# A change to a kernel

A Trainium2 kernel in Tile for eight cores. Each change is traced through the code before it is run; then its result is given, and at the end why.

## The inputs

From the reference program:

~~~python
kernel_name = 'mk_adaln_d1_jaxref_r8_bed3bb'
_drawn_inputs = setup_float32
def setup_float32(seed: int=0):
    np.random.seed(seed)
    _w = jnp.asarray
    def _L0_attn_setup():
        import math
        import jax, jax.numpy as jnp
        import numpy as np
        B, S, D, H = (2, 256, 128, 16)
        HD = D // H
        key = jax.random.key(0)
        k1, k2, k3 = jax.random.split(key, 3)
        h = jax.random.normal(k1, (B, S, D), dtype=jnp.float32)
        Wqvk = jax.random.normal(k2, (D, 3 * D), dtype=jnp.float32) * (1.0 / math.sqrt(D))
        Wo = jax.random.normal(k3, (D, D), dtype=jnp.float32) * (1.0 / math.sqrt(D))
        return {'h': h, 'Wqvk': Wqvk, 'Wo': Wo}
    _L0_attn_in = _L0_attn_setup()
    def _L0_ffn_setup():
        import jax, jax.numpy as jnp
        import numpy as np
        B, S, D = (2, 256, 128)
        E, H, K = (8, 704, 2)
        N_RESERVED = 4
        key = jax.random.key(0)
        ks = jax.random.split(key, 5)
        scale = 0.02
        x = jax.random.normal(ks[0], (B, S, D), dtype=jnp.float32)
        gate_w = jax.random.normal(ks[1], (E, D), dtype=jnp.float32) * scale
        w1 = jax.random.normal(ks[2], (E, D, H), dtype=jnp.float32) * scale
        w3 = jax.random.normal(ks[3], (E, D, H), dtype=jnp.float32) * scale
        w2 = jax.random.normal(ks[4], (E, H, D), dtype=jnp.float32) * scale
        return {'x': x, 'gate_w': gate_w, 'w1': w1, 'w2': w2, 'w3': w3}
    _L0_ffn_in = _L0_ffn_setup()
    _L0_c = _w((lambda *s: np.random.randn(*s).astype(np.float32) * 0.05)(8, 128))
    _L0_wmod = _w((lambda *s: np.random.randn(*s).astype(np.float32) * 0.05)(128, 6 * 128) * 128 ** (-0.5))
    _d = {'L0_attn_h': _L0_attn_in['h'], 'L0_attn_Wqvk': _L0_attn_in['Wqvk'], 'L0_attn_Wo': _L0_attn_in['Wo'], 'L0_ffn_gate_w': _L0_ffn_in['gate_w'], 'L0_ffn_w1': _L0_ffn_in['w1'], 'L0_ffn_w2': _L0_ffn_in['w2'], 'L0_ffn_w3': _L0_ffn_in['w3'], 'L0_c': _L0_c, 'L0_wmod': _L0_wmod}
    _x0 = _d['L0_attn_h']
    _d['L0_attn_h'] = jax.random.normal(jax.random.fold_in(jax.random.key(0), 1), (8, 256, 128), dtype=_x0.dtype)
    del _x0
    return _d
def setup_float32(seed=0):
    import zlib
    import numpy as np
    out = dict(_drawn_inputs(seed))
    spreads = {}
    factors = {'L0_ffn_gate_w': 8.0, 'L0_ffn_w1': 8.0, 'L0_ffn_w2': 8.0, 'L0_ffn_w3': 8.0}
    for name, (base, spread) in spreads.items():
        noise = np.random.default_rng([zlib.crc32(name.encode()), seed]).standard_normal(out[name].shape)
        drawn = base * np.exp(spread * noise) if base else spread * noise
        out[name] = jnp.asarray(drawn.astype(out[name].dtype))
    for name, factor in factors.items():
        out[name] = (out[name] * factor).astype(out[name].dtype)
    return out
def setup_inputs():
    return {k: jnp.asarray(v).astype(jnp.bfloat16) for k, v in setup_float32(0).items()}
~~~

## The kernel

This version passes the check below.

~~~python
from contextlib import ExitStack
import numpy as np
from concourse import mybir, bass
CORES = ("core_a", "core_b", "hbm")
BF = mybir.dt.bfloat16
F32 = mybir.dt.float32
ALU = mybir.AluOpType
ACTF = mybir.ActivationFunctionType
X = mybir.AxisListType.X
E, H, NCH = 4, 704, 22
SCALE = 128.0 ** -0.5
def input_shard_spec():
    return {"L0_attn_h": (CORES, None, None), "L0_c": (CORES, None)}
def bc(ap, axis, n):
    ap = ap.unsqueeze(axis)
    shape = list(ap.shape)
    shape[axis] = n
    return ap.to_broadcast(shape)
def kernel(tc, ins, outs):
    nc = tc.nc
    out = outs[0]
    x, Wqvk, Wo = ins["L0_attn_h"], ins["L0_attn_Wqvk"], ins["L0_attn_Wo"]
    gw, w1, w2, w3 = ins["L0_ffn_gate_w"], ins["L0_ffn_w1"], ins["L0_ffn_w2"], ins["L0_ffn_w3"]
    c, wmod = ins["L0_c"], ins["L0_wmod"]
    V, S, G, T = nc.vector, nc.scalar, nc.gpsimd, nc.tensor
    with tc.sbuf_pool(name="sb", bufs=1) as sb, tc.psum_pool(name="ps", bufs=1) as ps, ExitStack() as ctx:
        _n = [0]
        ps2 = [None]
        ctx1 = ctx.enter_context(ExitStack())
        ctx2 = ctx.enter_context(ExitStack())
        def t_(shape, dt=BF, name=None):
            return sb.tile(shape, dt, name=name)
        def tmp(shape, dt=F32):
            _n[0] += 1
            return sb.tile(shape, dt, name=f"tmp{_n[0]}")
        def p_(tag, shape, dt=F32, pool=None):
            _n[0] += 1
            pool = ps if tag in ("sA", "sB") else ps2[0]
            if pool is None:
                pool = ps2[0] = ctx2.enter_context(tc.psum_pool(name="ps2", bufs=1))
            return pool.tile(shape, dt, name=f"ps{_n[0]}", tag=tag, bufs=1)
        xs = t_([128, 2, 128], BF, "xs")
        ccol = t_([128, 1], BF, "ccol")
        wm = t_([128, 768], BF, "wm")
        wq = t_([128, 384], BF, "wq")
        wo = t_([128, 128], BF, "wo")
        gwb = t_([128, 4], BF, "gwb")
        w1s = t_([128, E, H], BF, "w1s")
        w3s = t_([128, E, H], BF, "w3s")
        w2s = t_([128, NCH, 128], BF, "w2s")
        every = [t_([128, 8, 128], BF, f"every{i}") for i in range(2)]
        idb = t_([128, 128], BF, "idb")
        idf = tmp([128, 128])
        msk = t_([128, 128], BF, "msk")
        wqm = t_([128, 4, 128], BF, "wqm")
        vaug = t_([128, 2, 16, 9], BF, "vaug")
        half = tmp([128, 1])
        w2g = t_([128, NCH + 2, 128], BF, "w2g")
        w1f = w1s[:].rearrange("p e h -> p (e h)")
        w3f = w3s[:].rearrange("p e h -> p (e h)")
        ET = mybir.EngineType
        with tc.manual_schedule(engines={ET.PE, ET.DVE, ET.Activation, ET.Pool, ET.SP}), \
                tc.collective(replica_groups=[list(range(8))], shared_outs=[every[0][:], every[1][:]], sems=2) as cc:
            nc.sync.dma_start(out=xs[:], in_=x[0].rearrange("(t p) d -> p t d", p=128))
            nc.scalar.dma_start(out=ccol[:], in_=c.rearrange("o d -> d o"))
            nc.sync.dma_start(out=wm[:], in_=wmod[:, :])
            nc.sync.dma_start(out=wq[:], in_=Wqvk[:, :])
            nc.sync.dma_start(out=w1s[:], in_=w1[0:4].rearrange("e d h -> d e h"))
            nc.sync.dma_start(out=w3s[:], in_=w3[0:4].rearrange("e d h -> d e h"))
            nc.sync.dma_start(out=wo[:], in_=Wo[:, :])
            nc.sync.dma_start(out=gwb[:], in_=gw[0:4, :].rearrange("e d -> d e"))
            w2v = w2[0:4].rearrange("e h d -> (e h) d").rearrange("(c p) d -> p c d", p=128)
            nc.sync.dma_start(out=w2s[:, 0:11, :], in_=w2v[:, 0:11, :])
            nc.sync.dma_start(out=w2s[:, 11:22, :], in_=w2v[:, 11:22, :])
            S.preload_act_table_set("exp_and_others")
            zt = t_([128, 512], BF, "zt")
            V.memset(zt[:], 0.0)
            V.memset(idb[:], 1.0)
            V.memset(msk[:], 0.0)
            V.memset(half[:], -0.5)
            sts = [tmp([128, 9]) for _ in range(4)]
            for st in sts:
                V.memset(st[:, 6:8], 0.0)
                V.memset(st[:, 8:9], 128 * 1e-5)
            for e in range(E):
                V.memset(w2g[0:64, 6 * e, :] if e % 2 else w2g[64:128, 6 * e + 5, :], 0.0)
            V.memset(wqm[:], 0.0)
            V.memset(vaug[:, :, :, 8:9], 1.0)
            G.affine_select(idb[:], idb[:], [[1, 128]], ALU.is_equal, 0.0, base=0, channel_multiplier=-1)
            G.affine_select(msk[:], msk[:], [[1, 128]], ALU.is_ge, -1.0e30, base=0, channel_multiplier=-1)
            G.tensor_copy(idf[:], idb[:])
            def ln_stats(k, src):
                mv, rs = tmp([128, 2]), tmp([128, 1])
                V.bn_stats(sts[k][:, 0:6], src)
                V.bn_aggr(mv[:], sts[k][:])
                G.tensor_tensor(rs[:], mv[:, 1:2], half[:], ALU.pow)
                return mv, rs
            def premask(s_p):
                for gg in range(2):
                    T.matmul(s_p[:, gg, :], lhsT=idb[:], rhs=bc(msk[:], 1, 4), start=True, stop=False)
            def warm(ap, n=1):
                for _ in range(n):
                    T.matmul(ap, lhsT=zt[:, 0:128], rhs=zt[:], start=True, stop=True)
            sA, sB = p_("sA", [128, 2, 512]), p_("sB", [128, 2, 512])
            warm(sA[:, 0, :], 3)
            premask(sA)
            premask(sB)
            ps1 = ctx1.enter_context(tc.psum_pool(name="ps1", bufs=1))
            def b_(k, shape, dt=F32):
                _n[0] += 1
                return ps1.tile(shape, dt, name=f"b{_n[0]}", tag=f"b{k}", bufs=1)
            ln1 = [None, None]
            ln1[0] = ln_stats(0, xs[:, 0, :])
            th, sc = tmp([128, 1]), tmp([128, 1])
            S.activation(th[:], ccol[:], ACTF.Tanh, scale=0.5)
            V.scalar_tensor_tensor(sc[:], th[:], 1.0, ccol[:], ALU.add, ALU.mult)
            s3 = t_([128, 3], BF, "s3")
            r1, r2 = tmp([128, 1]), tmp([128, 1])
            st1, mv1, rs1 = sts[1], tmp([128, 2]), tmp([128, 1])
            V.bn_stats(st1[:, 0:6], xs[:, 1, :])
            V.tensor_copy(s3[:, 0:1], sc[:])
            V.bn_aggr(mv1[:], st1[:])
            V.tensor_tensor(r1[:], sc[:], s3[:, 0:1], ALU.subtract)
            G.tensor_tensor(rs1[:], mv1[:, 1:2], half[:], ALU.pow)
            ln1[1] = (mv1, rs1)
            mcol_p = b_(1, [128, 4])
            wrm = b_(4, [128, 512])
            for k, j in enumerate((1, 4, 0, 3)):
                T.matmul(mcol_p[:, k:k + 1], lhsT=wm[:, j * 128:(j + 1) * 128], rhs=s3[:, 0:1], start=True, stop=True)
            for j in range(4):
                S.copy(wqm[:].rearrange("p j (g jj e) -> p j g jj e", g=4, jj=4)[:, j, :, j, :],
                       wq[:, 0:128].rearrange("p (g jj e) -> p g jj e", g=4, jj=4)[:, :, j, :])
            mcol = tmp([128, 4])
            CA, CB, SA, SB = (mcol[:, k:k + 1] for k in range(4))
            hT, kT, qm, xns, hps = [], [], [], [], []
            for i in range(2):
                xns.append(t_([128, 128], BF, f"xn{i}"))
                hps.append(b_(2 + i, [128, 128], BF))
                hT.append(t_([128, 128], BF, f"hT{i}"))
                qm.append(t_([128, 4, 128], BF, f"qm{i}"))
                kT.append(t_([128, 128], BF, f"kT{i}"))
            def xnorm(i):
                mv, rs = ln1[i]
                V.tensor_scalar(xns[i][:], xs[:, i, :], mv[:, 0:1], rs[:], ALU.subtract, ALU.mult)
                T.transpose(hps[i][:], xns[i][:], idb[:])
            warm(wrm[:], 1)
            xnorm(0)
            warm(wrm[:], 1)
            V.tensor_scalar(mcol[:, 0:2], mcol_p[:, 0:2], 0.5, 1.0, ALU.mult, ALU.add)
            V.tensor_scalar(mcol[:, 2:4], mcol_p[:, 2:4], 0.5, None, ALU.mult)
            V.tensor_copy(s3[:, 1:2], r1[:])
            xnorm(1)
            V.tensor_tensor(r2[:], r1[:], s3[:, 1:2], ALU.subtract)
            V.tensor_scalar(hT[0][:], hps[0][:], CA, SA, ALU.mult, ALU.add)
            S.activation(hT[1][:], hps[1][:], ACTF.Identity, scale=CA, bias=SA)
            V.tensor_copy(s3[:, 2:3], r2[:])
            k0 = b_(1, [128, 128])
            T.matmul(k0[:], lhsT=wq[:, 256:384], rhs=hT[0][:], start=True, stop=True)
            qa = b_(2, [128, 256])
            for j in range(2):
                T.matmul(qa[:, j * 128:(j + 1) * 128], lhsT=wqm[:, j, :], rhs=hT[0][:], start=True, stop=True)
            qb = b_(3, [128, 256])
            for j in range(2):
                T.matmul(qb[:, j * 128:(j + 1) * 128], lhsT=wqm[:, j + 2, :], rhs=hT[0][:], start=True, stop=True)
            k1 = b_(1, [128, 128])
            T.matmul(k1[:], lhsT=wq[:, 256:384], rhs=hT[1][:], start=True, stop=True)
            v0 = b_(4, [128, 128])
            T.matmul(v0[:], lhsT=hT[0][:], rhs=wq[:, 128:256], start=True, stop=True)
            S.copy(kT[0][:], k0[:])
            V.tensor_copy(qm[0][:, 0:2, :].rearrange("p j s -> p (j s)"), qa[:])
            S.copy(qm[0][:, 2:4, :].rearrange("p j s -> p (j s)"), qb[:])
            q1 = b_(2, [128, 512])
            for j in range(4):
                T.matmul(q1[:, j * 128:(j + 1) * 128], lhsT=wqm[:, j, :], rhs=hT[1][:], start=True, stop=True)
            V.tensor_copy(kT[1][:], k1[:])
            V.tensor_copy(qm[1][:].rearrange("p j s -> p (j s)"), q1[:])
            V.tensor_copy(vaug[:, 0, :, 0:8], v0[:].rearrange("p (h e) -> p h e", e=8))
            P = {}
            def score_mm(s_p, i, tt, gp, masked):
                for gg in range(2):
                    g = 2 * gp + gg
                    T.matmul(s_p[:, gg, :], lhsT=kT[tt][32 * g:32 * g + 32, :],
                             rhs=qm[i][32 * g:32 * g + 32].rearrange("p j s -> p (j s)"), start=not masked, stop=True)
            def expo(s_p, i, tt, gp):
                pt = t_([128, 8, 128], BF, f"P{i}{tt}{gp}")
                S.activation(pt[:].rearrange("p h s -> p (h s)"), s_p[:].rearrange("p a b -> p (a b)"), ACTF.Exp, scale=SCALE)
                P[(i, tt, gp)] = pt
            def av(o_p, i, gp):
                tts = [0] if i == 0 else [1, 0]
                for k in range(8):
                    h = 8 * gp + k
                    for n, tt in enumerate(tts):
                        T.matmul(o_p[:, h, :], lhsT=P[(i, tt, gp)][:, k, :], rhs=vaug[:, tt, h, :],
                                 start=(n == 0), stop=(n == len(tts) - 1))
            rds, flags = {}, {}
            ons, oTs, x2, lns, xn2s, h2, h2f, cws = {}, {}, {}, {}, {}, {}, {}, {}
            def normalize(i, o_p):
                on = t_([128, 16, 8], BF, f"on{i}")
                rd = tmp([128, 16])
                V.reciprocal(rd[:], o_p[:, :, 8])
                rds[i] = rd
                V.tensor_tensor(on[:], o_p[:, :, 0:8], bc(rd[:], 2, 8), ALU.mult)
                ons[i] = on
            def mid_t(i):
                oT_p = p_("m", [128, 128], BF)
                T.transpose(oT_p[:], ons[i][:].rearrange("p h e -> p (h e)"), idb[:])
                oT = t_([128, 128], BF, f"oT{i}")
                V.tensor_copy(oT[:], oT_p[:])
                oTs[i] = oT
            def mid_wo(i):
                wo_p = p_("m", [128, 128])
                T.matmul(wo_p[:], lhsT=oTs[i][:], rhs=wog[:], start=True, stop=True)
                x2[i] = tmp([128, 128])
                V.tensor_tensor(x2[i][:], wo_p[:], xs[:, i, :], ALU.add)
            def mid_ln(i):
                lns[i] = ln_stats(2 + i, x2[i][:])
            def mid_xn(i):
                mv, rs = lns[i]
                xn2s[i] = tmp([128, 128])
                V.tensor_scalar(xn2s[i][:], x2[i][:], mv[:, 0:1], rs[:], ALU.subtract, ALU.mult)
            def mid_h(i):
                hp = p_("m", [128, 128])
                T.transpose(hp[:], xn2s[i][:], idf[:])
                h2[i] = t_([128, 128], BF, f"h2{i}")
                V.tensor_scalar(h2[i][:], hp[:], CB, SB, ALU.mult, ALU.add)
                h2f[i] = tmp([128, 128])
                S.activation(h2f[i][:], hp[:], ACTF.Identity, scale=CB, bias=SB)
            gst = {}
            def gate(i, stage):
                if stage == 0:
                    lg_p = p_("m", [128, 4])
                    T.matmul(lg_p[:], lhsT=h2f[i][:], rhs=gwT[:], start=True, stop=True)
                    lg = lgs[i]
                    V.tensor_copy(lg[:, 0:4], lg_p[:])
                    gst[i] = [tmp([128, 8]), tmp([128, 1]), tmp([128, 4]), tmp([128, 4]), tmp([128, 4])]
                    cws[i] = tmp([128, 4])
                    return
                m8, hs, dl, th_, mk = gst[i]
                lg = lgs[i]
                if stage == 1:
                    V.max(m8[:], lg[:])
                elif stage == 2:
                    V.tensor_tensor(hs[:], m8[:, 0:1], m8[:, 1:2], ALU.add)
                    V.tensor_scalar(mk[:], lg[:, 0:4], m8[:, 1:2], 0.5, ALU.is_ge, ALU.mult)
                elif stage == 5:
                    S.activation(th_[:], dl[:], ACTF.Tanh, scale=0.5)
                elif stage == 3:
                    V.scalar_tensor_tensor(dl[:], lg[:, 0:4], 2.0, hs[:].to_broadcast([128, 4]), ALU.mult, ALU.subtract)
                elif stage == 4:
                    V.scalar_tensor_tensor(cws[i][:], th_[:], 1.0, mk[:], ALU.add, ALU.mult)
            def check(i):
                rd, top, ne, bad = rds[i], tmp([128, 16]), tmp([128, 16]), tmp([128, 1])
                V.tensor_scalar(top[:], rd[:], 1.0e30, None, ALU.min)
                V.scalar_tensor_tensor(ne[:], rd[:], 1.0e-30, top[:], ALU.max, ALU.not_equal, accum_out=bad[:])
                cnt = p_("m", [1, 1])
                T.matmul(cnt[:], lhsT=bad[:], rhs=onef[:], start=True, stop=True)
                fi = t_([1, 1], mybir.dt.int32, f"flag{i}")
                V.tensor_scalar(fi[:], cnt[:], 0.5, None, ALU.is_gt)
                flags[i] = fi
            def exact(i):
                T_, nh = 128 * (i + 1), 4 // (i + 1)
                oall = tmp([128, 16, 9])
                S.preload_act_table_set("exp_and_others")
                for h0 in range(0, 16, nh):
                    g = h0 // 4
                    s_p = p_("o", [128, nh, T_])
                    for k in range(nh):
                        j = (h0 + k) % 4
                        for tt in range(i + 1):
                            dst = s_p[:, k, tt * 128:(tt + 1) * 128]
                            if tt == i:
                                T.matmul(dst, lhsT=msk[:], rhs=idb[:], start=True, stop=False)
                            T.matmul(dst, lhsT=qm[i][32 * g:32 * g + 32, j, :], rhs=kT[tt][32 * g:32 * g + 32, :],
                                     start=tt != i, stop=True)
                    nm = sb.tile([128, nh], F32, name=f"nm{i}{h0}", tag=f"nm{i}", bufs=1)
                    V.tensor_reduce(nm[:], s_p[:], axis=X, op=ALU.max, negate=True)
                    V.tensor_scalar(nm[:], nm[:], SCALE, None, ALU.mult)
                    pn = sb.tile([128, nh, T_], BF, name=f"pn{i}{h0}", tag=f"pn{i}", bufs=1)
                    for k in range(nh):
                        S.activation(pn[:, k, :], s_p[:, k, :], ACTF.Exp, bias=nm[:, k:k + 1], scale=SCALE)
                    pT_p = p_("m", [128, nh, T_], BF)
                    for k in range(nh):
                        for tt in range(i + 1):
                            T.transpose(pT_p[:, k, tt * 128:(tt + 1) * 128], pn[:, k, tt * 128:(tt + 1) * 128], idb[:])
                    pT = sb.tile([128, nh, T_], BF, name=f"pT{i}{h0}", tag=f"pT{i}", bufs=1)
                    V.tensor_copy(pT[:], pT_p[:])
                    ov = p_("m", [128, nh, 9])
                    for k in range(nh):
                        for tt in range(i + 1):
                            T.matmul(ov[:, k, :], lhsT=pT[:, k, tt * 128:(tt + 1) * 128], rhs=vaug[:, tt, h0 + k, :],
                                     start=tt == 0, stop=tt == i)
                    V.tensor_copy(oall[:, h0:h0 + nh, :], ov[:])
                S.preload_act_table_set("silu_and_others")
                rd = tmp([128, 16])
                V.reciprocal(rd[:], oall[:, :, 8])
                on = t_([128, 16, 8], BF, f"onx{i}")
                V.tensor_tensor(on[:], oall[:, :, 0:8], bc(rd[:], 2, 8), ALU.mult)
                oT_p = p_("m", [128, 128], BF)
                T.transpose(oT_p[:], on[:].rearrange("p h e -> p (h e)"), idb[:])
                oT = t_([128, 128], BF, f"oTx{i}")
                V.tensor_copy(oT[:], oT_p[:])
                wo_p = p_("m", [128, 128])
                T.matmul(wo_p[:], lhsT=oT[:], rhs=wog[:], start=True, stop=True)
                x2x = tmp([128, 128])
                V.tensor_tensor(x2x[:], wo_p[:], xs[:, i, :], ALU.add)
                mv, rs = ln_stats(2 + i, x2x[:])
                xn = tmp([128, 128])
                V.tensor_scalar(xn[:], x2x[:], mv[:, 0:1], rs[:], ALU.subtract, ALU.mult)
                hp = p_("m", [128, 128])
                T.transpose(hp[:], xn[:], idf[:])
                hb, hf = t_([128, 128], BF, f"h2x{i}"), tmp([128, 128])
                V.tensor_scalar(hb[:], hp[:], CB, SB, ALU.mult, ALU.add)
                V.tensor_scalar(hf[:], hp[:], CB, SB, ALU.mult, ALU.add)
                lg_p = p_("m", [128, 4])
                T.matmul(lg_p[:], lhsT=hf[:], rhs=gwT[:], start=True, stop=True)
                lg, m8, hs, dl, th_, mk, cw = lgs[i], tmp([128, 8]), tmp([128, 1]), tmp([128, 4]), tmp([128, 4]), tmp([128, 4]), tmp([128, 4])
                V.tensor_copy(lg[:, 0:4], lg_p[:])
                V.max(m8[:], lg[:])
                V.tensor_tensor(hs[:], m8[:, 0:1], m8[:, 1:2], ALU.add)
                V.tensor_scalar(mk[:], lg[:, 0:4], m8[:, 1:2], 0.5, ALU.is_ge, ALU.mult)
                V.scalar_tensor_tensor(dl[:], lg[:, 0:4], 2.0, hs[:].to_broadcast([128, 4]), ALU.mult, ALU.subtract)
                S.activation(th_[:], dl[:], ACTF.Tanh, scale=0.5)
                V.scalar_tensor_tensor(cw[:], th_[:], 1.0, mk[:], ALU.add, ALU.mult)
                y = None
                for q in range(0, NCH, 2):
                    ab_p = p_("o", [128, 2, 256])
                    for wsel, wf in enumerate((w1f, w3f)):
                        for k in range(2):
                            T.matmul(ab_p[:, wsel, k * 128:(k + 1) * 128], lhsT=wf[:, (q + k) * 128:(q + k + 1) * 128], rhs=hb[:],
                                     start=True, stop=True)
                    sl = sb.tile([128, 256], BF, name=f"slx{i}{q}", tag=f"slx{i}", bufs=1)
                    hh = sb.tile([128, 2, 128], BF, name=f"hhx{i}{q}", tag=f"hhx{i}", bufs=1)
                    S.activation(sl[:], ab_p[:, 0, :], ACTF.Silu)
                    V.tensor_tensor(hh[:].rearrange("p a b -> p (a b)"), sl[:], ab_p[:, 1, :], ALU.mult)
                    for k in range(2):
                        for sl_ in SLOTS[q + k]:
                            e = sl_ // 6
                            if sl_ % 6 == 0:
                                y = p_("m", [128, 128])
                            T.matmul(y[:], lhsT=hh[:, k, :], rhs=w2g[:, sl_, :], start=(sl_ % 6 == 0), stop=(sl_ % 6 == 5))
                            if sl_ % 6 == 5:
                                V.scalar_tensor_tensor(acc[i][:] if e == 3 else x2x[:], y[:], cw[:, e:e + 1], x2x[:], ALU.mult, ALU.add)
            def guard(i):
                fl = nc.values_load(flags[i][0:1, 0:1], engines=[ET.PE, ET.DVE, ET.Activation, ET.Pool], min_val=0, max_val=1)
                with tc.If(fl == 1):
                    exact(i)
            def w2scale(es):
                for e in es:
                    c0, odd = (11 * e + 1) // 2, e % 2
                    if odd:
                        G.tensor_tensor(w2g[64:128, 6 * e, :], w2s[64:128, c0 - 1, :], gB[64:128, 1, :], ALU.mult)
                    G.tensor_tensor(w2g[:, 6 * e + odd:6 * e + odd + 5, :], w2s[:, c0:c0 + 5, :], bc(gB[:, 1, :], 1, 5), ALU.mult)
                    if not odd:
                        G.tensor_tensor(w2g[0:64, 6 * e + 5, :], w2s[0:64, c0 + 5, :], gB[0:64, 1, :], ALU.mult)
            SLOTS = {}
            for ch in range(NCH):
                SLOTS[ch] = [ch] if ch < 5 else [5, 6] if ch == 5 else [ch + 1] if ch < 16 else [17, 18] if ch == 16 else [ch + 2]
            GR = [list(range(q0, min(q0 + 4, NCH))) for q0 in range(0, NCH, 4)]
            abp, hhs, acc, ypt = {}, {}, {}, {}
            YB = {0: "ooom", 1: "omom"}
            def ab_mm(i, q):
                ab_p = p_("s" + "ABC"[(6 * i + q) % 3], [128, 2, 512])
                for wsel, wf in enumerate((w1f, w3f)):
                    for k, ch in enumerate(GR[q]):
                        T.matmul(ab_p[:, wsel, k * 128:(k + 1) * 128], lhsT=wf[:, ch * 128:(ch + 1) * 128], rhs=h2[i][:],
                                 start=True, stop=True)
                abp[(i, q)] = ab_p
            sls = {}
            def silu(i, q):
                n = len(GR[q])
                sls[(i, q)] = sb.tile([128, 512], BF, name=f"sl{i}{q}", tag="sl", bufs=4)
                S.activation(sls[(i, q)][:, 0:n * 128], abp[(i, q)][:, 0, 0:n * 128], ACTF.Silu)
            def glu(i, q):
                n = len(GR[q])
                ab_p = abp[(i, q)]
                sl = sls[(i, q)]
                hh = sb.tile([128, 4, 128], BF, name=f"hh{i}{q}", tag="hh", bufs=4)
                V.tensor_tensor(hh[:].rearrange("p a b -> p (a b)")[:, 0:n * 128], sl[:, 0:n * 128], ab_p[:, 1, 0:n * 128], ALU.mult)
                hhs[(i, q)] = hh
            YS = {0: {0: ("o", 3), 18: ("m", 1)}, 1: {0: ("o", 2), 12: ("m", 1), 18: ("o", 1)}}
            def y_mm(i, q):
                if q == 0:
                    acc[i] = x2[i]
                for k, ch in enumerate(GR[q]):
                    for sl_ in SLOTS[ch]:
                        e = sl_ // 6
                        if sl_ in YS[i]:
                            tag, n = YS[i][sl_]
                            yt = p_(tag, [128, n, 128])
                            for j in range(n):
                                ypt[(i, e + j)] = yt[:, j, :]
                        T.matmul(ypt[(i, e)], lhsT=hhs[(i, q)][:, k, :], rhs=w2g[:, sl_, :],
                                 start=(sl_ % 6 == 0), stop=(sl_ % 6 == 5))
            def combine(i, e):
                nacc = tmp([128, 128]) if e < 3 else t_([128, 128], BF, f"mine{i}")
                V.scalar_tensor_tensor(nacc[:], ypt[(i, e)], cws[i][:, e:e + 1], acc[i][:], ALU.mult, ALU.add)
                acc[i] = nacc
            def send(i):
                inc = cc.remote_dma_broadcast_einops(every[i][:], acc[i][:], remote_sem=cc.sems[i], repeat="R (q e) f -> S (R q) e f", sizes={"e": 8})
                cc.wait_inc(cc.sems[i], inc, acquire=[every[i][:]])
                nc.sync.dma_start(out=out[:, i * 128:(i + 1) * 128, :].rearrange("r (q e) d -> r q (e d)", e=8), in_=every[i][:].rearrange("p e f -> p (e f)"))
            score_mm(sA, 0, 0, 0, True)
            expo(sA, 0, 0, 0)
            score_mm(sB, 0, 0, 1, True)
            expo(sB, 0, 0, 1)
            gB_p = b_(1, [128, 2, 128])
            for k in range(3):
                T.matmul(gB_p[:], lhsT=s3[:, k:k + 1].to_broadcast([128, 128]),
                         rhs=wm[:].rearrange("p (a b d) -> p a b d", a=2, b=3)[:, :, 2, :],
                         start=(k == 0), stop=(k == 2))
            v1 = b_(4, [128, 128])
            T.matmul(v1[:], lhsT=hT[1][:], rhs=wq[:, 128:256], start=True, stop=True)
            sg, ab, gB = tmp([128, 2, 128]), tmp([128, 2, 128]), tmp([128, 2, 128])
            V.tensor_scalar(sg[:], gB_p[:], 0.0, 0.5, ALU.is_ge, ALU.subtract)
            V.tensor_copy(vaug[:, 1, :, 0:8], v1[:].rearrange("p (h e) -> p h e", e=8))
            V.scalar_tensor_tensor(ab[:], gB_p[:], 2.0, sg[:], ALU.mult, ALU.mult)
            V.scalar_tensor_tensor(gB[:], ab[:], 0.5, sg[:], ALU.max, ALU.mult)
            gwT = tmp([128, 4])
            onef = tmp([128, 1])
            G.memset(onef[:], 1.0)
            wog = t_([128, 128], BF, "wog")
            G.tensor_tensor(wog[:], wo[:], gB[:, 0, :], ALU.mult)
            G.tensor_copy(gwT[:], gwb[:])
            lgs = [tmp([128, 8]), tmp([128, 8])]
            for i in range(2):
                G.memset(lgs[i][:, 4:8], -3.0e38)
            ctx1.close()
            o0 = p_("o", [128, 16, 9])
            m0 = p_("m", [128, 512])
            sC = p_("sC", [128, 2, 512])
            premask(sC)
            score_mm(sC, 1, 1, 0, True)
            expo(sC, 1, 1, 0)
            sA2 = p_("sA", [128, 2, 512])
            score_mm(sA2, 1, 0, 0, False)
            expo(sA2, 1, 0, 0)
            av(o0, 0, 0)
            av(o0, 0, 1)
            warm(m0[:], 2)
            normalize(0, o0)
            sB2 = p_("sB", [128, 2, 512])
            premask(sB2)
            score_mm(sB2, 1, 1, 1, True)
            expo(sB2, 1, 1, 1)
            mid_t(0)
            sC2 = p_("sC", [128, 2, 512])
            score_mm(sC2, 1, 0, 1, False)
            expo(sC2, 1, 0, 1)
            S.preload_act_table_set("silu_and_others")
            mid_wo(0)
            wA = p_("sA", [128, 2, 512])
            warm(wA[:, 0, :], 2)
            mid_ln(0)
            o1 = p_("o", [128, 16, 9])
            av(o1, 1, 0)
            warm(wA[:, 0, :], 3)
            mid_xn(0)
            w2scale([0])
            mid_h(0)
            av(o1, 1, 1)
            normalize(1, o1)
            ab_mm(0, 0)
            silu(0, 0)
            mid_t(1)
            ab_mm(0, 1)
            silu(0, 1)
            mid_wo(1)
            glu(0, 0)
            gate(0, 0)
            ab_mm(0, 2)
            silu(0, 2)
            w2scale([1])
            mid_ln(1)
            gate(0, 1)
            glu(0, 1)
            gate(0, 2)
            check(0)
            y_mm(0, 0)
            ab_mm(0, 3)
            mid_xn(1)
            gate(0, 3)
            silu(0, 3)
            gate(0, 5)
            glu(0, 2)
            mid_h(1)
            y_mm(0, 1)
            ab_mm(0, 4)
            gate(0, 4)
            silu(0, 4)
            w2scale([2, 3])
            glu(0, 3)
            gate(1, 0)
            y_mm(0, 2)
            ab_mm(0, 5)
            silu(0, 5)
            gate(1, 1)
            glu(0, 4)
            gate(1, 2)
            check(1)
            y_mm(0, 3)
            ab_mm(1, 0)
            silu(1, 0)
            combine(0, 0)
            glu(0, 5)
            gate(1, 3)
            y_mm(0, 4)
            ab_mm(1, 1)
            silu(1, 1)
            gate(1, 5)
            combine(0, 1)
            glu(1, 0)
            gate(1, 4)
            y_mm(0, 5)
            ab_mm(1, 2)
            silu(1, 2)
            combine(0, 2)
            glu(1, 1)
            combine(0, 3)
            guard(0)
            send(0)
            for q in range(6):
                if q + 3 < 6:
                    ab_mm(1, q + 3)
                    silu(1, q + 3)
                y_mm(1, q)
                if q + 2 < 6:
                    glu(1, q + 2)
                if q == 2:
                    combine(1, 0)
                if q == 3:
                    combine(1, 1)
            combine(1, 2)
            combine(1, 3)
            guard(1)
            send(1)
~~~

## The check

Each version is built for the chip and then run in the instruction-level simulator with its race detector on. The run must end, and the outputs must be finite and agree with the reference within bounds. A version can fail by a data race, a semaphore race, a deadlock, NaN or inf, wrong values, a read of memory that it has not written, or a refusal by the build. The simulator fills memory that was never written with NaN and refuses most reads of bytes that still belong to an earlier tile. Tile gives a tile its slot at its first write; tiles of one tag take their slots in the order in which the code first writes them, while other ready work may be reordered; a deadlock over slots is found when the kernel is built.

## Change 1, to the kernel above

~~~diff
--- before.py
+++ after.py
@@ -248,15 +248,18 @@
                     V.scalar_tensor_tensor(dl[:], lg[:, 0:4], 2.0, hs[:].to_broadcast([128, 4]), ALU.mult, ALU.subtract)
                 elif stage == 4:
                     V.scalar_tensor_tensor(cws[i][:], th_[:], 1.0, mk[:], ALU.add, ALU.mult)
+            bads = {}
             def check(i):
                 rd, top, ne, bad = rds[i], tmp([128, 16]), tmp([128, 16]), tmp([128, 1])
                 V.tensor_scalar(top[:], rd[:], 1.0e30, None, ALU.min)
                 V.scalar_tensor_tensor(ne[:], rd[:], 1.0e-30, top[:], ALU.max, ALU.not_equal, accum_out=bad[:])
+                bads[i] = bad
+            def load_flag():
                 cnt = p_("m", [1, 1])
-                T.matmul(cnt[:], lhsT=bad[:], rhs=onef[:], start=True, stop=True)
-                fi = t_([1, 1], mybir.dt.int32, f"flag{i}")
-                V.tensor_scalar(fi[:], cnt[:], 0.5, None, ALU.is_gt)
-                flags[i] = fi
+                for i in range(2):
+                    T.matmul(cnt[:], lhsT=bads[i][:], rhs=onef[:], start=i == 0, stop=i == 1)
+                V.tensor_scalar(flag[:], cnt[:], 0.5, None, ALU.is_gt)
+                return nc.values_load(flag[0:1, 0:1], engines=[ET.PE, ET.DVE, ET.Activation, ET.Pool], min_val=0, max_val=1)
             def exact(i):
                 T_, nh = 128 * (i + 1), 4 // (i + 1)
                 oall = tmp([128, 16, 9])
@@ -340,10 +343,6 @@
                             T.matmul(y[:], lhsT=hh[:, k, :], rhs=w2g[:, sl_, :], start=(sl_ % 6 == 0), stop=(sl_ % 6 == 5))
                             if sl_ % 6 == 5:
                                 V.scalar_tensor_tensor(acc[i][:] if e == 3 else x2x[:], y[:], cw[:, e:e + 1], x2x[:], ALU.mult, ALU.add)
-            def guard(i):
-                fl = nc.values_load(flags[i][0:1, 0:1], engines=[ET.PE, ET.DVE, ET.Activation, ET.Pool], min_val=0, max_val=1)
-                with tc.If(fl == 1):
-                    exact(i)
             def w2scale(es):
                 for e in es:
                     c0, odd = (11 * e + 1) // 2, e % 2
@@ -417,6 +416,7 @@
             V.scalar_tensor_tensor(gB[:], ab[:], 0.5, sg[:], ALU.max, ALU.mult)
             gwT = tmp([128, 4])
             onef = tmp([128, 1])
+            flag = t_([1, 1], mybir.dt.int32, "flag")
             G.memset(onef[:], 1.0)
             wog = t_([128, 128], BF, "wog")
             G.tensor_tensor(wog[:], wo[:], gB[:, 0, :], ALU.mult)
@@ -516,8 +516,6 @@
             combine(0, 2)
             glu(1, 1)
             combine(0, 3)
-            guard(0)
-            send(0)
             for q in range(6):
                 if q + 3 < 6:
                     ab_mm(1, q + 3)
@@ -525,11 +523,16 @@
                 y_mm(1, q)
                 if q + 2 < 6:
                     glu(1, q + 2)
+                if q == 1:
+                    fl = load_flag()
                 if q == 2:
                     combine(1, 0)
                 if q == 3:
                     combine(1, 1)
             combine(1, 2)
             combine(1, 3)
-            guard(1)
+            with tc.If(fl == 1):
+                exact(0)
+                exact(1)
+            send(0)
             send(1)
~~~

### Trace

1. Hunks in order.
 - `check(i)`: loses its PSUM tile of tag "m", its matmul and its flag tile, and stores `bads[i] = bad`.
 - New `load_flag()`: one "m" tile [1,1], two fp32 matmuls over `bads[0]` and `bads[1]`, one DVE write of `flag`, one register load on four engines.
 - `guard` is deleted.
 - `flag`, an int32 [1,1] SBUF tile, is created next to `onef`.
 - `guard(0)` and `send(0)` leave the place after `combine(0, 3)`.
 - In the last loop, `fl = load_flag()` runs at q == 1.
 - At the end, one `tc.If(fl == 1)` holds `exact(0)` and `exact(1)`, followed by `send(0)` and `send(1)`.

2. Names. `load_flag` closes over `flag` and `onef`, both bound in `kernel` after the def and before the call in the loop. `bads` is bound before `check`. `fl` is bound at q == 1 and used after the loop. `flags` stays as an unused dict. No name is unbound at its use.

3. Who writes the bytes first? `bads[0]` gets its value from `accum_out=bad[:]` in `check(0)`, and `bads[1]` likewise in `check(1)`. Both calls precede `y_mm(0, 3)`, far ahead of the loop. Each is a `tmp([128, 1])` under its own name, so neither slot is reused. `onef` is filled by `G.memset(onef[:], 1.0)`. `flag` is written by `V.tensor_scalar(flag[:], cnt[:], 0.5, None, ALU.is_gt)` before the load. Nothing is read unwritten.

4. Operand rules. lhsT [128,1] fp32 and rhs [128,1] fp32 give a [1,1] fp32 result in PSUM. DVE reads that one PSUM input and writes SBUF. Pool only loads from SBUF; it touches no PSUM. All are legal.

5. Accumulation. Is the pair of matmuls a proper group? i=0 has `start` true and `stop` false; i=1 has the reverse. The Trainium skill, on PSUM, says a first matmul clears the bits over its whole 2 KiB bank in the quadrants written, and a later one adds where the bit is set. Could another group lie in that bank? Tag "m" has one buffer whose largest tile is `m0` at 512 fp32, exactly one bank. No other matmul comes between the two on PE, and the loop's open y group sits in "o". The sum is at most 2 x 16 x 128 = 4096, and any single bad entry gives at least 1 > 0.5. The flag is therefore the OR of the two old flags.

6. Slots of tag "m" around the new tile. Before the loop, the last "m" tile is slot 18 of i=0, made in `y_mm(0, 4)` at chunk 16 and read last by `combine(0, 3)`, before the loop. For i=1:
 - q=0: chunks 0-3, slots 0-3, "o" tile made.
 - q=1: chunks 4-7, slots 4, 5, 6, 7, 8, no new tile; then `cnt` takes "m".
 - q=2: chunks 8-11, slots 9-12. Slot 12 asks for "m", and must wait for `cnt`'s reader, the DVE compare emitted at q=1.
 - q=4: chunk 16 gives slots 17 and 18, and slot 18 takes "o" after `combine(1, 1)` at q=3.
 Every earlier holder's last reader is emitted before the next first write. Had `load_flag` come after q=2's matmuls, it would have waited for `combine(1, 2)`, which follows the loop; at q=1 that does not arise.

7. The removed "m" tiles in `check`. After `check(0)`, the next "m" writer is `mid_h(1)`, whose predecessor is now `lg_p` of gate(0,0), read by a DVE copy in the same call. After `check(1)` the next is slot 18 of i=0, whose predecessor is `lg_p` of gate(1,0), likewise read. The chain only gets shorter.

8. Can the engines cycle at q=1? PE runs `ab_mm(1, 4)`, `y_mm(1, 1)`, the two cnt matmuls, then a load awaiting DVE. DVE has `glu(1, 3)` ahead of the compare. That needs `silu(1, 3)` from q=0, itself fed by `ab_mm(1, 3)`, all earlier on their queues. `glu(1, 3)` also takes an `hh` slot: it is the tenth `hh` tile of four buffers, so it follows the sixth, hh(0,5), read by `y_mm(0, 5)` before the loop. ACT's load follows `silu(1, 4)`, fed by `ab_mm(1, 4)` ahead of PE's load. Pool's scaling work was issued earlier. No edge points back.

9. The register between load and branch. `fl` lives over q=2 to 5 and the combines. `flag` is written once, so the SBUF word cannot change beneath four loads. No other `values_load` remains, and no printed line rewrites a register in that stretch. How registers are allotted is not printed; nothing shown makes the value stale.

10. The If body. `exact(0)` needs `qm[0]`, `kT[0]`, `vaug`, `wog`, `w2g`, `gwT`, `lgs[0]`, `xs`: all uniquely named tiles, and none is overwritten between the old and new places. `lgs[0]` is rewritten inside the body, but the gate for i=0 finished long before. `sts[2]` is likewise free. `acc[0]` is still `mine0`, because the loop changes only `acc[1]`; `acc[1]` is `mine1` after `combine(1, 3)`. The tags "o" and "m" are free by then: ypt(1,3) and ypt(1,2) are read by the last combines. In exact(0), s_p is 4 x 128 fp32; in exact(1), 2 x 256; each fills one bank. The temporaries nm, pn, pT, slx and hhx carry i in their tags. Each `exact` preloads the exp set and then returns to silu, so the second starts as the first did.

11. Does recomputing both halves change values when only one is bad? `exact` performs the max-subtracted softmax of the same function, so a good half is merely recomputed. With the flag at 0, both `mine` tiles keep the combine's results.

12. The sends. `send(0)` reads `mine0` after the If, whose DVE rewrite is tracked by Tile. Do the two broadcasts, now adjacent, collide? They use `cc.sems[0]` with `every[0]` and `cc.sems[1]` with `every[1]`, so no increment can meet the other wait. The skill's DMA page warns about two transfers in flight sharing one semaphore; here each has its own. All eight cores run the same order, and each broadcast precedes its own wait, so no core waits for one that is itself held by a later send. The output DMA follows `acquire=[every[i][:]]`, and the two write disjoint row ranges 0-127 and 128-255.

13. Space: one flag tile replaces two, and nothing else is added. SBUF does not grow.

14. Weighing. No fault was found. The riskiest new access is `cnt` in the single "m" bank amid the i=1 y groups; it is closed by `YS` giving "m" only at slot 12, first reached at q=2, after the compare has been emitted. Residual doubt lies in the long-lived register and the adjacent sends, whose internals are not printed. The forecast is a pass.

Verdict before the run: it passes the check (chance of passing: 88 in 100).

### Result

The version passed the check.

## Why change 1 passed

A near version deadlocked:

~~~text
concourse.bass_interp.DeadlockException: Deadlock detected!
Tile ps103_665 (needed by I-666, InstMatmult from kernel.py::260) is waiting for a slot of tag 'm' of pool 'ps2' (bufs=1); all of that tag's slots are held by ps101_659.
If the tiles on a line above must be live at the same time, raise bufs= for their tag or give some of them another tag.
Core 0, ins I-667, InstMatmult from kernel.py::260 deadlocked waiting for instruction I-666, InstMatmult from kernel.py::260 to start in instruction I-667
Core 0, ins I-668, InstTensorScalarPtr from kernel.py::261 deadlocked waiting for instruction I-667, InstMatmult from kernel.py::260 to complete in instruction I-668
[cut]
~~~

From that version to this one:

~~~diff
--- before.py
+++ after.py
@@ -524,7 +524,8 @@
                 if q + 2 < 6:
                     glu(1, q + 2)
+                if q == 1:
+                    fl = load_flag()
                 if q == 2:
                     combine(1, 0)
-                    fl = load_flag()
                 if q == 3:
                     combine(1, 1)
~~~

The place most likely to break is the one-buffer PSUM tag "m" that `cnt` shares with one of the i=1 accumulators. `YS` puts `12: ("m", 1)` in it: chunk 11 in `y_mm(1, 2)` opens expert 2's tile. PE fills that tile through slot 17, at chunk 16 (q=4), and only `combine(1, 2)`, after the loop, reads it.

With `if q == 1: fl = load_flag()`, `cnt` takes the slot before slot 12 is reached. Its predecessor, `ypt[(0, 3)]`, was read by `combine(0, 3)` before the loop, and its own reader, the `is_gt` compare, comes straight after its matmuls. So slot 12 can follow.

The near version calls `load_flag()` after `combine(1, 0)` at q=2. Counting `_n` from the first `tmp` through that trip, `ab_mm(1, 5)`, the slot-12 tile, combine's `tmp` and `cnt` take the numbers 100 to 103, so ps101 is the slot-12 tile and ps103 is `cnt`. I-666, the first count matmul, waits for ps101's release. That needs `combine(1, 2)`, which needs slots 13 to 17, issued later on PE: a cycle. I-667 is the second matmul, queued behind it on PE, and I-668 is the DVE compare, which waits for I-667.

The deciding rule is in the message: a tile waits while all the slots of its tag are held. The cycle was found in building, so nothing reached a chip.

The trace in hindsight. The forecast was right. Step 6 decided it: it ran the slots trip by trip and named the near version's failure, "it would have waited for `combine(1, 2)`, which follows the loop". Recounts agree: q=1 covers slots 4 to 8, slot 12 falls at chunk 11, `glu(1, 3)` makes the tenth `hh` tile, and the flag sum is at most 4096. 

Step 9 rested on register allotment that is not printed; the pass shows no fault from it, but does not prove that `fl` kept its value until the `tc.If`, since by step 11 recomputing a good half leaves the outputs right. The pass does settle in the simulator that the adjacent sends in step 12 do not race. Whether the arm with `exact` was entered on the test's inputs is not shown, so what steps 10 and 11 say of the values computed in it stands on the code alone.

To carry over. When a one-buffer PSUM tile is moved into a loop, list the tag's holders trip by trip, and check that the holder before it has its last reader issued without needing later work on the queue that the new tile's writer blocks.
